# A change to a kernel

A Trainium2 kernel in raw Bass. Each change is traced through the code before it is run; then its result is given, and at the end why.

## The inputs

The reference program's inputs, by name, type and shape:

~~~text
L0_attn_x: float32 [8, 1024, 256]
L0_attn_W_in: float32 [256, 1024]
L0_attn_W_conv: float32 [512, 3]
L0_attn_W_x: float32 [512, 48]
L0_attn_W_dt: float32 [16, 512]
L0_attn_b_dt: float32 [512]
L0_attn_A_log: float32 [512, 16]
L0_attn_D_param: float32 [512]
L0_attn_W_out: float32 [512, 256]
L0_ffn_router_w: float32 [8, 256]
L0_ffn_wg: float32 [8, 256, 1024]
L0_ffn_wu: float32 [8, 256, 1024]
L0_ffn_wd: float32 [8, 1024, 256]
~~~

## The kernel

This version passes the check below. Parts that the changes do not touch are left out, as marked.

~~~python
from contextlib import ExitStack
import concourse.bass as bass
from concourse import mybir
F32 = mybir.dt.float32
F32R = mybir.dt.float32r
BF16 = mybir.dt.bfloat16
F16 = mybir.dt.float16
I32 = mybir.dt.int32
U32 = mybir.dt.uint32
U16 = mybir.dt.uint16
ACT = mybir.ActivationFunctionType
ALU = mybir.AluOpType
AX = mybir.AxisListType
P = 128
BATCH, SEQ, DM = 8, 1024, 256
TOK = BATCH * SEQ
DI, NST, RANK = 512, 16, 16
XD = RANK + 2 * NST
CL = 512
CHUNKS = TOK // CL
DT = DI // P
LT = CL // P
KD = DM // P
TILES = TOK // P
TG, TI = 4, TOK // P // 4
EPS = 1e-5
HIGH_BITS = -1 << 12
EXP_AND_LOG = "natural_log_exp_and_others"
NE, FF = 8, 1024
CAP = max(1, int(1.25 * TOK / NE))
LB = 2
N_TAPS = 3
GATE = [f"r{t}" for t in range(DT)]
FRONT = ["xd", "ud0", "ud1", "cT"] + [f"d{t}" for t in range(DT)]
RAW = [f"u{t}" for t in range(DT)]
# ... lines 36 to 45 stand in the diff
           "lg": (0, 57, 57, 61, 62)}
READ_AT = {"r0": 3, "r1": 5, "C0": 4, "C1": 11, "r2": 9, "r3": 14, "xd": 25, "cT": 27, "u0": 37, "d0": 29, "d1": 34,
           "d2": 37, "d3": 40, "u1": 45, "ud0": 48, "u2": 54, "xt0": 52, "xt1": 54, "ud1": 57, "u3": 63, "lg": 63}
BEFORE_TURN = ('C0', 'cT', 'd0', 'o1', 'r0', 'r3', 'u3', 'ud0', 'ud1')
O_BLOCKS = ((2, 3), (0, 1))
SLOTS = NST * DT
SUM_LATE_AT = 24
SEED_AT, ACC_READ_AT = (7, 9), (7, 9)
SILU_AT, EXP_AT, LN_AT, NORM_AT, GATE_AT = 19, (42, 46), (49, 50), (40, 44, 45, 47), {5: 1, 6: 0}
SMALL_AT, ADD_AT, DU_AT = 9, 15, 15
DBU = [n % 3 for n in range(NST - 1)] + [1]
DBU_BACK = [next(k for k in range(1, NST) if DBU[(n - k) % NST] == DBU[n]) for n in range(NST)]
CARRY_ORDER = [n - DBU_BACK[n] for n in range(3, NST)] + [(n - DBU_BACK[n]) % NST for n in range(3)]
CARRY_HELD = NST - 2
FIRST_DECAY_AT = 59
BG = 2
GROUPS = NST // BG
LEAD_FILLS = 12
LEAD_READS = 0
FIRST = [f"v{t}" for t in range(DT)]
FIRST_FILL_AT = {"v0": (0, 0, 0, 0, 0, 0, 2), "v1": (1, 0, 0, 0, 1, 2, 3), "v2": (0, 2, 2, 3, 3, 4, 5), "v3": (1, 5,
                 6, 6, 8, 8, 9), "r0": (0, 6, 11), "r1": (0, 11, 13), "r2": (1, 12, 14), "r3": (0, 16, 16), "xd":
                 (0, 20, 21, 22, 24), "u0": (1, 21, 22, 24, 27, 27, 28), "cT": (0, 28), "d0": (1, 32), "d1": (0,
                 32), "d2": (1, 33), "u1": (1, 38, 38, 40, 41, 42, 46), "d3": (0, 35), "ud0": (0, 46), "u2": (1, 46,
                 49, 50, 52, 52, 54), "ud1": (0, 51), "u3": (0, 55, 56, 59, 60, 61, 62)}
FIRST_READ_AT = {"r0": 12, "r1": 15, "r2": 16, "r3": 18, "xd": 27, "cT": 30, "u0": 31, "d0": 33, "d1": 35, "d2": 37,
                 "u1": 48, "d3": 39, "ud0": 51, "u2": 62, "ud1": 54, "u3": 63, "v0": 3, "v1": 4, "v2": 6, "v3": 13}
FIRST_SILU_AT, FIRST_EXP_AT, FIRST_LN_AT = 20, (42, 44), (47, 48)
class Stage:
    def __init__(self, c, parity, main, front, raw, close):
        self.c, self.parity, self.other = c, parity, 1 - parity
        self.main, self.front, self.raw, self.close = main, front, raw, close
        self.last = close and not main
        first = isinstance(c, int) and c == 0
        fill_at = {**FILL_AT, **FIRST_FILL_AT} if first else FILL_AT
        self.fill_at = dict(sorted(fill_at.items(), key=lambda x: x[1][1]))
        self.read_at = {**READ_AT, **FIRST_READ_AT} if first else READ_AT
        self.silu_at = FIRST_SILU_AT if first else SILU_AT
        self.exp_at, self.ln_at = (FIRST_EXP_AT, FIRST_LN_AT) if first else (EXP_AT, LN_AT)
        self.soft_order = sorted(self.exp_at + self.ln_at)
        self.fills = [n for n in self.fill_at if n in GATE and main or n in FRONT and front or n in RAW and raw
                      or n in (CLOSE_LAST if self.last else CLOSE) and close or n in FIRST]
    def base(self):
        first = LEAD_FILLS + len(FIRST) + len(GATE) + len(FRONT) + len(RAW)
        if not isinstance(self.c, int) or 1 <= self.c < CHUNKS - 1:
            return self.c * len(FILL_AT) + (first - len(FILL_AT))
        if self.c < 1:
            return LEAD_FILLS
        last = first + len(FILL_AT) * (CHUNKS - 2) - len(RAW)
        return last + (len(GATE) + len(CLOSE) if self.c == CHUNKS else 0)
    def nth_full(self, name):
        return self.base() + sorted(self.fills, key=lambda x: (self.fill_at[x][-1], x not in BEFORE_TURN)).index(name)
    def base_read(self):
        k = len(VECTOR_READ)
        if not isinstance(self.c, int):
            first = LEAD_READS + len(FIRST) + len(GATE) + len(FRONT) + len(RAW)
            return self.c * (len(FILL_AT) - k) + (first - len(FILL_AT) + k)
        return self.base() - (LEAD_FILLS - LEAD_READS) - max(0, self.c - 1) * k
    def nth_read(self, name):
        read = [x for x in self.fills if x not in VECTOR_READ]
        return self.base_read() + sorted(read, key=lambda x: self.read_at[x]).index(name)
    def wait_bank(self, pe, name, ring_read, rows_summed, scanned):
        same = [x for x in self.fills if self.fill_at[x][0] == self.fill_at[name][0]]
        k = same.index(name)
        if k and same[k - 1] in VECTOR_READ:
            pe.wait_ge(rows_summed, self.c * LT - (LB if same[k - 1] == "o0" else 0))
        else:
            wait_over(pe, ring_read, self.nth_read(same[k - 1]) + 1 if k else self.base_read())
        late = [x for x in same if self.fill_at[x][1] > EARLY_SLOT]
        if self.main and self.fill_at[name][0] == EARLY_BANK and late and name == late[0]:
            pe.wait_ge(scanned, self.c * SLOTS + EARLY_SLOT + 1)
    def early_bank_free(self):
        used = [x for x in self.fills if self.fill_at[x][0] == EARLY_BANK and x in self.read_at
                and self.read_at[x] <= EARLY_AT]
        return self.nth_read(max(used, key=lambda x: self.read_at[x])) + 1 if used else self.base_read()
    def da_bank_free(self, slot):
        return self.c * SLOTS + slot - (3 if slot == EARLY_SLOT + 2 else 1)
    def state_before(self, n, back):
        if n >= back:
            return (self.c * NST + (n - back), n - back, self.parity) if self.main else None
        before_ran = self.close
        return (self.c * NST + (n - back), n - back + NST, self.other) if before_ran else None
def over_chunks(eng, emit):
    emit(Stage(0, 0, True, True, True, False))
    for c in range(1, CHUNKS - 3):
        emit(Stage(c, c % 2, True, True, True, True))
    emit(Stage(CHUNKS - 3, 1, True, True, True, True))
    emit(Stage(CHUNKS - 2, 0, True, True, False, True))
    emit(Stage(CHUNKS - 1, 1, True, False, False, True))
    emit(Stage(CHUNKS, 0, False, False, False, True))
def wait_over(eng, semaphore, value):
    if not isinstance(value, int) or value > 0:
        eng.wait_ge(semaphore, value)
def attention(nc, a, dram, k, logits, ident):
    with ExitStack() as ctx:
# ... lines 141 to 168 left out
        yacc = [sb(f"yacc{i}", [P, LB, DI]) for i in range(2)]
# ... lines 170 to 197 left out
        acc_bank = [ctx.enter_context(nc.psum_tensor(f"acc{i}", [P, DT, P], F32)) for i in range(LB)]
# ... lines 199 to 220 left out
        ring_full = sem("ring_full")
        ring_read = sem("ring_read")
# ... lines 223 to 230 left out
        da_ready = sem("da_ready")
# ... lines 232 to 246 left out
        rows_measured = sem("rows_measured")
# ... lines 248 to 250 left out
        shift_ready = sem("shift_ready")
# ... lines 252 to 270 left out
        LEAD = ["e0", "e1", "e2", "e3", "xd", "ud0", "d0", "d1", "d2", "d3", "cT", "ud1"]
        acc_flat = [acc[:].rearrange("p t q -> p (t q)") for acc in acc_bank]
        lead_bank = {"e0": acc_flat[0], "e1": acc_flat[1], "e2": hd_bank, "e3": w2_bank, "xd": gen_bank[0],
                     "ud0": gen_bank[1], "d0": da_bank[0], "d1": da_bank[1], "d2": acc_flat[0], "d3": acc_flat[1],
                     "cT": hd_bank, "ud1": w2_bank}
# ... lines 276 to 282 left out
        def _(sp):
# ... lines 284 to 305 left out
            def chunk(s):
# ... lines 307 to 315 left out
                if s.main and s.front:
                    r3_full, next_column = value(s.nth_full("r3") + 1), value(c * HALF_PADDED + (HALF_PADDED + 1 + parity))
                if s.front:
                    xd_read = value(s.nth_read("xd") + 1)
                if s.close:
                    shifted = value(c)
                for g in range(GROUPS):
# ... lines 323 to 335 left out
                    if g == 6 and s.main:
                        if s.close:
                            sp.wait_ge(shift_ready, shifted)
# ... lines 339 to 352 left out
        def _(pool):
# ... lines 354 to 361 left out
            def chunk(s):
                c, parity, other = s.c, s.parity, s.other
                for n in range(NST):
                    if n in GATE_AT and s.close and not s.last:
                        half = GATE_AT[n]
                        if half == 1:
                            pool.wait_ge(gate_ready, c)
                            pool.wait_ge(acc_read, c * LB)
# ... lines 370 to 374 left out
                    if n == SMALL_AT and s.close and not s.last:
# ... lines 376 to 382 left out
                        nc.gpsimd.tensor_tensor(shift[:], minus_mean[:], rstd[:], ALU.mult).then_inc(shift_ready, 1)
# ... lines 384 to 429 left out
            def scale_last(h):
                rows = slice(O_BLOCKS[h][0], O_BLOCKS[h][0] + LB)
                before = CHUNKS - 1
                pool.wait_ge(moments_ready, before * LT + (h + 1) * LB)
# ... lines 434 to 440 left out
                nc.gpsimd.tensor_tensor(shift[:, rows], minus_mean[:, rows], rstd[:, rows], ALU.mult
                                        ).then_inc(shift_ready, 1)
# ... lines 443 to 446 left out
        def _(act):
# ... lines 448 to 465 left out
                half = slice(h * (DT // 2), (h + 1) * (DT // 2))
                for t in range(h * (DT // 2), (h + 1) * (DT // 2)):
                    act.wait_ge(lead_relu, t + 1)
                    nc.scalar.activation(tmp[:, t, :], lead_bank[f"d{t}"][:], ACT.Abs, bias=b_dt[:, t:t + 1]
                                         ).then_inc(lead_abs, 1)
                act.wait_ge(lead_abs, (h + 1) * (DT // 2))
                nc.scalar.activation(tmp[:, half, :], tmp[:, half, :], ACT.Exp, scale=-1.0).then_inc(soft_step, 1)
                act.wait_ge(soft_step, 2 * h + 1)
                nc.scalar.activation(tmp[:, half, :], tmp[:, half, :], ACT.Ln, bias=1.0).then_inc(soft_step, 1)
            act.wait_ge(ring_full, LEAD.index("ud1") + 1)
            nc.scalar.activation(yacc[0][:, 1, :], lead_bank["ud1"][:], ACT.Copy).then_inc(lead_evicted, 1)
            act.wait_ge(a_step, 2)
            def read_fill(s, name):
                c, other = s.c, s.other
                bank = gen_bank[s.fill_at[name][0]]
                act.wait_ge(ring_full, s.nth_full(name) + 1)
                what, j = name.rstrip("0123"), int(name[-1]) if name[-1].isdigit() else 0
                if what in ("u", "v"):
                    if j == 0:
                        act.wait_ge(u_ready, c + 2 if what == "u" else 1)
                    last = nc.scalar.activation(u_raw[:, j, :], bank[:], ACT.Copy)
                elif what == "r":
                    if j == 0:
                        act.wait_ge(delta_ready, c + 1)
                    last = nc.scalar.activation(tmp[:, j, :], bank[:], ACT.Copy)
                elif what == "xd":
                    act.wait_ge(b_stored, c * 16 + 16)
                    last = nc.scalar.activation(xdT[:], bank[0:XD, :], ACT.Copy)
                elif what == "ud":
                    last = nc.scalar.activation(yacc[other][:, j, :], bank[:], ACT.Copy)
                elif what == "cT":
                    if s.close:
                        act.wait_ge(summed, c * (NST * LB))
                        act.wait_ge(scaled, c * (NST * LB))
                    last = nc.scalar.activation(c_tok[other][:], bank[:, 0:LT * XD].rearrange(
                        "p (l n) -> p l n", l=LT), ACT.Copy)
                elif what == "d":
                    if j == 0:
                        act.wait_ge(gate_ready, c + 1)
                    nc.scalar.activation(tmp[:, j, :], bank[:], ACT.Abs, bias=b_dt[:, j:j + 1])
                    last = nc.scalar.activation(delta[other][:, j, :], bank[:], ACT.Relu, bias=b_dt[:, j:j + 1])
                elif what == "C":
                    last = nc.scalar.activation(yT[:, :, j * P:(j + 1) * P], bank[:].rearrange(
                        "p (t q) -> p t q", t=DT), ACT.Copy)
                elif what == "xt":
                    last = nc.scalar.activation(x1T[:, j, :], bank[:], ACT.Copy)
                else:
                    dst = logits[:, bass.ds((c - 1) * (LT * NE), LT * NE)]
                    last = nc.scalar.activation(dst, bank[:, 0:LT * NE], ACT.Copy)
                last.then_inc(ring_read, 1)
            def scale_state(state, i):
                index, n, parity = state
                act.wait_ge(w2_ready, index * LB + (i + 1))
                if not isinstance(index, int) or index >= 2:
                    act.wait_ge(acc_added, index * LB + (i - 3))
                nc.scalar.activation(hTC[(2 * n + i) % 4][:], w2_bank[:], ACT.Copy,
                                     scale=c_tok[parity][:, LB + i, RANK + NST + n:RANK + NST + n + 1]
                                     ).then_inc(scaled, 1)
            def chunk(s):
                c, parity, other = s.c, s.parity, s.other
                for slot in range(SLOTS):
                    n, t = slot // DT, slot % DT
                    if s.main:
                        if slot == 0:
                            act.wait_ge(delta_ready, c + 1)
                        if slot != EARLY_SLOT:
# ... lines 532 to 545 stand in the diff
                        nc.scalar.activation(yT[:, :, (LB + i) * P:(LB + i + 1) * P], acc_bank[i][:], ACT.Copy
                                             ).then_inc(acc_read, 1)
                    for name in s.fills:
                        if s.read_at.get(name) == slot:
                            read_fill(s, name)
                    if s.last and slot == READ_AT["C1"]:
                        act.wait_ge(top_shifted, 1)
                        nc.scalar.activation(tops["exps"], tops["shifted"], ACT.Exp).then_inc(top_exp, 1)
                    if slot == EARLY_AT and s.main:
                        en, et = EARLY_SLOT // DT, EARLY_SLOT % DT
                        wait_over(act, ring_read, s.early_bank_free())
                        nc.scalar.activation(gen_bank[EARLY_BANK][:], delta[parity][:, et, :], ACT.Exp,
                                             scale=a_neg[:, et, en:en + 1]).then_inc(da_ready, 1)
                    if slot == s.silu_at and s.main:
                        act.wait_ge(ring_read, s.nth_read("r3") + 1)
                        if s.front:
                            act.wait_ge(du_ready, c + 1)
                            act.wait_ge(seeded, c * LB + LB)
                            nc.scalar.activation(u[:], u_raw[:], ACT.Silu).then_inc(u_ready, 1)
                        wait_over(act, gated, c * 2)
                        nc.scalar.activation(gate[:], tmp[:], ACT.Silu).then_inc(gate_ready, 1)
                        nc.scalar.preload_act_table_set(EXP_AND_LOG)
                    if slot in s.exp_at and s.front:
                        h = s.exp_at.index(slot)
                        if h == 0:
                            act.wait_ge(ring_read, s.nth_read("d3") + 1)
                        half = slice(h * (DT // 2), (h + 1) * (DT // 2))
                        nc.scalar.activation(tmp[:, half, :], tmp[:, half, :], ACT.Exp, scale=-1.0
                                             ).then_inc(soft_step, 1)
                    if slot in s.ln_at and s.front:
                        h = s.ln_at.index(slot)
                        act.wait_ge(soft_step, c * 4 + (5 + s.soft_order.index(s.exp_at[h])))
                        half = slice(h * (DT // 2), (h + 1) * (DT // 2))
                        nc.scalar.activation(tmp[:, half, :], tmp[:, half, :], ACT.Ln, bias=1.0
                                             ).then_inc(soft_step, 1)
                    if slot == FIRST_DECAY_AT and s.front and parity == 0:
                        act.wait_ge(first_scaled, c // 2 + 1)
                        nc.scalar.activation(first_da[:], first_arg[:], ACT.Exp).then_inc(first_decay, 1)
                    if slot in NORM_AT and s.close and not s.last:
                        l = NORM_AT.index(slot)
                        if l == 0:
                            act.wait_ge(shift_ready, c)
                            wait_over(act, x1_stored, c * 32 - 32)
                        nc.scalar.activation(x1[:, l, :], resid[:, l, :], ACT.Identity, bias=shift[:, l:l + 1],
                                             scale=rstd[:, l:l + 1]).then_inc(x1_ready, 1)
            def close_last(h):
                first = O_BLOCKS[h][0]
                act.wait_ge(shift_ready, CHUNKS - 1 + h + 1)
                if h == 0:
                    act.wait_ge(x1_stored, (CHUNKS - 1) * 32)
                for l in O_BLOCKS[h]:
                    nc.scalar.activation(x1[:, l, :], resid[:, l, :], ACT.Identity, bias=shift[:, l:l + 1],
                                         scale=rstd[:, l:l + 1]).then_inc(x1_ready, 1)
                act.wait_ge(closing_turned, h + 1)
                nc.scalar.activation(x1T[:, :, first * P:(first + LB) * P], da_bank[h][:].rearrange(
                    "p (k q) -> p k q", k=KD), ACT.Copy).then_inc(closing_copied, 1)
            over_chunks(act, chunk)
            for h in range(len(O_BLOCKS)):
                close_last(h)
            act.wait_ge(closing_routed, 1)
            nc.scalar.activation(logits[:, (CHUNKS - 1) * LT * NE:CHUNKS * LT * NE], w2_bank[:, 0:LT * NE], ACT.Copy
                                 ).then_inc(ring_read, 1)
        @block.vector
        def _(dve):
            dve.wait_ge(consts_set, N_CONSTS)
# ... lines 611 to 617 left out
            nc.vector.tensor_tensor(k["earlier"][:], k["same_rows"][:], behind[:], ALU.mult).then_inc(table_step, 1)
# ... lines 619 to 639 left out
            dve.wait_ge(ring_full, LEAD.index("xd") + 1)
            nc.vector.tensor_copy(xdT[:], lead_bank["xd"][0:XD, :]).then_inc(lead_copied, 1)
# ... lines 642 to 645 left out
            dve.wait_ge(ring_full, LEAD.index("cT") + 1)
            nc.vector.tensor_copy(c_tok[0][:], lead_bank["cT"][:, 0:LT * XD].rearrange("p (l n) -> p l n", l=LT)
# ... lines 648 to 665 left out
            def add_state(s, state, l):
                index, n, parity = state
                dve.wait_ge(hd_ready, index * LB + (l + 1))
                if n == 0 and index == 0:
                    dve.wait_ge(lead_evicted, DT + 2)
                    dve.wait_ge(lead_copied, 2)
                elif n == 0:
                    dve.wait_ge(ring_read, s.base_read())
                else:
                    dve.wait_ge(summed, index * LB + (l - 1))
                nc.vector.scalar_tensor_tensor(
                    out=yacc[parity][:, l, :], in0=hd_bank[:],
                    scalar=c_tok[parity][:, l, RANK + NST + n:RANK + NST + n + 1],
                    in1=yacc[parity][:, l, :], op0=ALU.mult, op1=ALU.add).then_inc(summed, 1)
# ... lines 680 to 682 left out
                dve.wait_ge(ring_full, s.nth_full(name) + 1)
                wait_over(dve, x1_ready, c * LT - LT)
                for l in O_BLOCKS[int(name[1])]:
                    nc.vector.tensor_tensor(resid[:, l, :], gen_bank[s.fill_at[name][0]][:, l % 2 * DM:(l % 2 + 1) * DM],
                                            x_rows[:, l, :], ALU.add).then_inc(rows_summed, 1)
            def measure_rows(s, name):
                dve.wait_ge(rows_summed, s.c * LT - (LB if name == "o0" else 0))
                for l in O_BLOCKS[int(name[1])]:
                    nc.vector.bn_stats(stats[:, l, :], resid[:, l, :]).then_inc(rows_measured, 1)
            def aggregate_rows(s, name):
                for l in O_BLOCKS[int(name[1])]:
                    nc.vector.bn_aggr(mean_var[:, l, :], stats[:, l, :]).then_inc(moments_ready, 1)
            chain = [0]
            def link(*several):
                for ins in several:
                    chain[0] += 1
                    ins.then_inc(top_step, 1)
                dve.wait_ge(top_step, chain[0])
            def close_last(s):
                v, c = nc.vector, s.c
                scores = logits[:, 0:EARLY * NE].rearrange("p (t e) -> p t e", e=NE)
                dve.wait_ge(ring_read, Stage(CHUNKS - 1, 1, True, False, False, True).nth_read("lg") + 1)
                link(v.tensor_reduce(tops["row_max"], scores, AX.X, ALU.max))
                v.tensor_tensor(tops["shifted"], scores, tops["row_max"].to_broadcast([P, EARLY, NE]), ALU.subtract
                                ).then_inc(top_shifted, 1)
                dve.wait_ge(gate_ready, c)
                dve.wait_ge(acc_read, c * LB)
                late = slice(LB * P, LT * P)
                v.tensor_tensor(yT[:, :, late], yT[:, :, late], gate[:, :, late], ALU.mult).then_inc(gated, 1)
                dve.wait_ge(ring_read, s.nth_read("C1") + 1)
                early = slice(0, LB * P)
                v.tensor_tensor(yT[:, :, early], yT[:, :, early], gate[:, :, early], ALU.mult).then_inc(gated, 1)
                first_choice(v, link, tops, EARLY, k["first_wins"][:], scores)
                sum_rows(s, "o0")
                measure_rows(s, "o0")
                dve.wait_ge(rows_measured, c * LT - LB)
                dve.wait_ge(shift_ready, c - 1)
                aggregate_rows(s, "o0")
                dve.wait_ge(top_exp, 1)
                left_over(v, link, tops)
                sum_rows(s, "o1")
                measure_rows(s, "o1")
                dve.wait_ge(rows_measured, c * LT)
                aggregate_rows(s, "o1")
                second_choice(v, link, tops, EARLY, k["first_wins"][:])
                link(v.tensor_tensor(k["fw"][:, :, :, 0:TI - 1].rearrange("p g e i -> p i g e"),
                                     by_group(tops["equal"]), by_group(tops["key"]), ALU.add))
            def chunk(s):
                c, parity = s.c, s.parity
                for slot in range(SLOTS):
                    n, t = slot // DT, slot % DT
                    if s.main:
                        dve.wait_ge(da_ready, c * 64 + DA_ORDER.index(slot) + 1)
                        if t == 0:
                            if parity == 0:
                                dve.wait_ge(dbu_ready, c * NST + n + 1)
                            else:
                                dve.wait_ge(folded, (c - 1) // 2 * NST + n + 1)
                            done = n - DBU_BACK[n]
                            if done >= 0 or s.close:
                                dve.wait_ge(w2_ready, c * (NST * LB) + LB * done + LB)
                            if done >= 0 and parity == 0:
                                dve.wait_ge(carried, c * (NST // 2) + CARRY_ORDER.index(done) + 1)
                            if done < 0 and parity == 1:
                                dve.wait_ge(carried, c * (NST // 2) + (CARRY_ORDER.index(done + NST) + 1 - NST // 2))
# ... lines 748 to 766 stand in the diff
                        measure_rows(s, "o1")
                    if slot == SUM_LATE_AT + 1 and s.close and not s.last:
                        dve.wait_ge(rows_measured, c * LT)
                        aggregate_rows(s, "o1")
            over_chunks(dve, chunk)
            close_last(Stage(CHUNKS, 0, False, False, False, True))
        @block.tensor
        def _(pe):
            pe.wait_ge(xt_loaded, 16)
            pe.wait_ge(w_loaded, 16)
            for t in range(DT):
                for k in range(KD):
                    last = nc.tensor.matmul(lead_bank[f"e{t}"][:], w_staging[:, k, t * P:(t + 1) * P],
                                            xT[:, k, N_TAPS - 1:N_TAPS - 1 + CL], start=k == 0, stop=k == KD - 1)
                last.then_inc(ring_full, 1)
            pe.wait_ge(weights_in, N_WEIGHTS * 16)
            for t in range(DT):
                if t < DT - 1:
                    pe.wait_ge(lead_u, t + 1)
                else:
                    pe.wait_ge(u_ready, 1)
                last = nc.tensor.matmul(lead_bank["xd"][0:XD, :], w_x[:, t, :], u[:, t, :], start=t == 0, stop=t == DT - 1)
            last.then_inc(ring_full, 1)
            pe.wait_ge(diag_ready, DT)
            def lead_ud(j):
                for t in range(DT):
                    last = nc.tensor.matmul(lead_bank[f"ud{j}"][:, t * P:(t + 1) * P], u[:, t, j * P:(j + 1) * P],
                                            diag_d[:, t, :], start=True, stop=True)
                last.then_inc(ring_full, 1)
            lead_ud(0)
            pe.wait_ge(lead_copied, 1)
            for t in range(DT):
                nc.tensor.matmul(lead_bank[f"d{t}"][:], w_dt[:, t * P:(t + 1) * P], xdT[0:RANK, :], start=True, stop=True
                                 ).then_inc(ring_full, 1)
            for l in range(LT):
                last = nc.tensor.matmul(lead_bank["cT"][:, l * XD:(l + 1) * XD], xdT[:, l * P:(l + 1) * P],
                                        ident[0:XD, 0:XD], start=True, stop=True)
            last.then_inc(ring_full, 1)
            lead_ud(1)
            pe.wait_ge(late_in, N_LATE * 16)
            pe.wait_ge(taps_ready, N_TAPS)
            def fill(s, name, part):
                c, other = s.c, s.other
                bank = gen_bank[s.fill_at[name][0]]
                parts = len(s.fill_at[name]) - 1
                if part == 0:
                    s.wait_bank(pe, name, ring_read, rows_summed, scanned)
                what, j = name.rstrip("0123"), int(name[-1]) if name[-1].isdigit() else 0
                if what in ("u", "v"):
                    if j == 0 and part == 0:
                        pe.wait_ge(xt_loaded, c * 16 + 48 if what == "u" else 32)
                    if name == "v1" and part == 0:
                        pe.wait_ge(lead_evicted, DT + 1)
                    tap, k = part // KD, part % KD
                    last = nc.tensor.matmul(bank[:], w_u[:, tap, k, j * P:(j + 1) * P], xT[:, k, tap:tap + CL],
                                            start=part == 0, stop=part == parts - 1)
                elif what == "r":
                    if j == 0 and part == 0:
                        pe.wait_ge(xr_loaded, c * 16 + 16)
                    last = nc.tensor.matmul(bank[:], w_r[:, part, j * P:(j + 1) * P], xT_r[:, part, :], start=part == 0,
                                            stop=part == KD - 1)
                elif what == "xd":
                    if part == 0:
                        pe.wait_ge(u_ready, c + 2)
                    last = nc.tensor.matmul(bank[0:XD, :], w_x[:, part, :], u[:, part, :], start=part == 0,
                                            stop=part == DT - 1)
                elif what == "cT":
                    pe.wait_ge(ring_read, s.nth_read("xd") + 1)
# ... lines 835 to 841 left out
                        last = nc.tensor.matmul(bank[:, t * P:(t + 1) * P], u[:, t, j * P:(j + 1) * P],
                                                diag_d[:, t, :], start=True, stop=True)
                elif what == "C":
                    pe.wait_ge(summed, c * (NST * LB) + (j - 1))
                    for t in range(DT):
                        last = nc.tensor.transpose(bank[:, t * P:(t + 1) * P], yacc[other][:, j, t * P:(t + 1) * P],
                                                   ident[:])
                elif what == "o":
                    if part == 0:
                        pe.wait_ge(gated, c * 2 + (j - 1))
                    for l, t in [(l, t) for l in O_BLOCKS[j] for t in range(DT)][2 * part:2 * part + 2]:
                        last = nc.tensor.matmul(bank[:, l % 2 * DM:(l % 2 + 1) * DM], yT[:, t, l * P:(l + 1) * P],
                                                w_out[:, t, :], start=t == 0, stop=t == DT - 1)
                elif what == "xt":
                    if j == 0:
                        pe.wait_ge(x1_ready, c * LT)
                    for l in range(LT):
                        last = nc.tensor.transpose(bank[:, l * P:(l + 1) * P], x1[:, l, j * P:(j + 1) * P], ident[:])
                else:
                    if part == 0:
                        pe.wait_ge(ring_read, s.nth_read("xt1") + 1)
                    for k in range(KD):
                        last = nc.tensor.matmul(bank[:, part * NE:(part + 1) * NE], x1T[:, k, part * P:(part + 1) * P],
                                                w_rt[:, k, :], start=k == 0, stop=k == KD - 1)
                if part == parts - 1:
                    last.then_inc(ring_full, 1)
            def turn(state, l):
                index, n, _ = state
                if l < LB:
                    wait_over(pe, summed, index * LB + l)
                    bank, done = hd_bank, hd_ready
                else:
                    wait_over(pe, scaled, index * LB + (l - LB))
                    bank, done = w2_bank, w2_ready
                for t in range(DT):
                    last = nc.tensor.transpose(bank[:, t * P:(t + 1) * P], hst[DBU[n]][:, t, l * P:(l + 1) * P],
                                               ident[:])
                last.then_inc(done, 1)
            def accumulate(state, i):
                index, n, _ = state
                pe.wait_ge(scaled, index * LB + (i + 1))
                for t in range(DT):
                    last = nc.tensor.matmul(acc_bank[i][:, t, :], hTC[(2 * n + i) % 4][:, t * P:(t + 1) * P], ident[:],
                                            start=False, stop=n == NST - 1, is_transpose=True, skip_group_check=True)
                last.then_inc(acc_added, 1)
            def seed(s, i):
                c = s.c
                pe.wait_ge(u_ready, c + 1)
                if s.close:
                    pe.wait_ge(acc_read, c * LB + (i - 1))
                for t in range(DT):
                    last = nc.tensor.matmul(acc_bank[i][:, t, :], diag_d[:, t, :], u[:, t, (LB + i) * P:(LB + i + 1) * P],
                                            start=t == 0, stop=False, skip_group_check=True)
                last.then_inc(seeded, 1)
            def chunk(s):
                c = s.c
                for slot in range(SLOTS):
                    n, q = slot // DT, slot % DT
                    one, two = s.state_before(n, 1), s.state_before(n, 2)
                    for name in s.fills:
                        if name in BEFORE_TURN:
                            for part in [k for k, at in enumerate(s.fill_at[name][1:]) if at == slot]:
                                fill(s, name, part)
                    if slot == DT and c == 0:
                        pe.wait_ge(lead_evicted, DT + 2)
                        pe.wait_ge(lead_copied, 2)
# ... lines 908 to 914 stand in the diff
                        seed(s, SEED_AT.index(slot))
                    for name in s.fills:
                        if name not in BEFORE_TURN:
                            for part in [k for k, at in enumerate(s.fill_at[name][1:]) if at == slot]:
                                fill(s, name, part)
            def close_last(h):
                first = O_BLOCKS[h][0]
                pe.wait_ge(x1_ready, (CHUNKS - 1) * LT + (h + 1) * LB)
                for kk in range(KD):
                    for i in range(LB):
                        last = nc.tensor.transpose(da_bank[h][:, (kk * LB + i) * P:(kk * LB + i + 1) * P],
                                                   x1[:, first + i, kk * P:(kk + 1) * P], ident[:])
                last.then_inc(closing_turned, 1)
                pe.wait_ge(closing_copied, h + 1)
                for l in O_BLOCKS[h]:
                    for kk in range(KD):
                        last = nc.tensor.matmul(w2_bank[:, l * NE:(l + 1) * NE], x1T[:, kk, l * P:(l + 1) * P],
                                                w_rt[:, kk, :], start=kk == 0, stop=kk == KD - 1)
                if h == len(O_BLOCKS) - 1:
                    last.then_inc(closing_routed, 1)
            over_chunks(pe, chunk)
            for h in range(len(O_BLOCKS)):
                close_last(h)
def make_ident(nc, ident):
    with nc.semaphore("ident_step") as ident_step, nc.Block() as block:
        @block.gpsimd
        def _(pool):
            nc.gpsimd.memset(ident[:], 0.0).then_inc(ident_step, 1)
            pool.wait_ge(ident_step, 1)
            nc.gpsimd.affine_select(out=ident[:], in_=ident[:], compare_op=ALU.not_equal, fill=1.0, base=0,
                                    pattern=[[-1, P]], channel_multiplier=1).then_inc(ident_step, 1)
            pool.wait_ge(ident_step, 2)
ST = CAP // P
SJ = 2
JT = ST // SJ
CHUNK = ((0, 4), (4, 3), (7, 3))
UNITS = (2, 4, 5)
JC = len(CHUNK)
FT_ = FF // P
NS = JC * FT_
WIDE = 4 * P
LAG, HS = 3, 6
PIECE = 2 * KD * P
PIECES = FT_ + FT_ // 2
NV = 5
QT = TILES // 8
PREPARE_AT = {1: (0, 1), 2: (2, 3), 3: (4, 5), 5: (6, 7), 6: (8, 9), 7: (10, 11), 9: (12, 13)}
LIST_AT = {6: (0, 1), 7: (2, 3), 8: (4, 5), 10: (6, 7)}
READ_LIST_AT = 11
TURN_AT = {16: 0, 17: 1, 18: 2}
LATE_TURN_AT = {1: 3, 2: 4}
FIRST_TURN_AT = {1: 2, 2: 3, 3: 4}
EVICT_AT = {LAG + FT_ * (j + 1): j for j in range(JC - 1)}
EVICT_LAST_AT = LAG - 1
G = 4
NG = TILES // G
ROW_BUFFERS = 14
IN_LIST, FREE_ROWS = 5, 2
ON_ACT = [3] * NG
FIRST_NORM_AT, NORM_LAG = 5, 4
MEASURE_OWN_AT = {15: 0, 22: 1}
OWN_NORM_AT = 21
LAST = NE - 1
def weight_buffers(nc, ctx):
    def sb(name, shape, dt=F32):
        return ctx.enter_context(nc.sbuf_tensor(name, shape, dt))
# ... lines 981 to 1039 left out
def route(nc, a, k, w, logits, ident):
    with ExitStack() as ctx:
# ... lines 1042 to 1047 left out
        tops.update({name: sb(f"last_{name}", [P, LT, 1])[:] for name in TOP_THIN})
        same_expert, same_rows = k["same_expert"], k["same_rows"]
        minus_half_same, earlier = k["minus_half_same"], k["earlier"]
# ... lines 1051 to 1070 left out
        slot = sb("slot", [P, 4 * P], U16)
        bank = ctx.enter_context(nc.psum_tensor("flip", [P, 4 * P], F32))
        total = ctx.enter_context(nc.psum_tensor("total", [P, 3], F32))
        before = [ctx.enter_context(nc.psum_tensor(f"before{i}", [P, 1], F32)) for i in range(2)]
# ... lines 1075 to 1178 left out
        def _(dve):
# ... lines 1180 to 1263 left out
            link(v.tensor_scalar(slot[:], bank[:], float(P - 1), None, ALU.add))
            def flat(t):
                return t[:].rearrange("p g e i -> p (g e i)")
            mark(v.tensor_scalar(flat(k["low"]), slot[:], P - 1, None, ALU.bitwise_and))
            link(v.tensor_scalar(flat(k["high"]), slot[:], 7, None, ALU.logical_shift_right))
def experts(nc, a, k, w, dram, ident, out):
    with ExitStack() as ctx:
# ... lines 1271 to 1360 left out
        shift_ready = sem("shift_ready2")
# ... lines 1362 to 1412 left out
        def _(pool):
# ... lines 1414 to 1443 left out
            def root(k):
# ... lines 1445 to 1453 left out
                nc.gpsimd.tensor_tensor(pair_shift[k][:], pair_minus_mean[k][:], pair_rstd[k][:], ALU.mult
                                        ).then_inc(shift_ready, 1)
                normalise(2 * k)
                normalise(2 * k + 1)
            def normalise(i):
                pool.wait_ge(shift_ready, i // 2 + 1)
# ... lines 1460 to 1708 left out
        def _(act):
# ... lines 1710 to 1738 left out
            def normalise(i):
                act.wait_ge(shift_ready, i // 2 + 1)
# ... lines 1741 to 1792 left out
        def _(pe):
# ... lines 1794 to 1807 left out
            def turn(e, u):
                pe.wait_ge(gathered[u], (e + 1) * (SJ * 16))
                if u == 0:
                    pe.wait_ge(token_ready, e + 1)
                if u >= 2:
                    pe.wait_ge(tr_read, e * JT + u - 1)
                for kk in range(KD):
                    for s in range(SJ):
                        last = nc.tensor.transpose(tr_bank[u % 2][:, kk, s * P:(s + 1) * P],
                                                   xg[:, u * SJ + s, kk * P:(kk + 1) * P], ident[:])
                last.then_inc(tr_full, 1)
# ... lines 1819 to 1851 left out
            def expert(e, par, kind):
                if kind == "start":
                    make_list(0, range(8), True)
                    for u in range(UNITS[0]):
                        turn(0, u)
                    return
                late = FIRST_TURN_AT if kind == "mid0" else LATE_TURN_AT
                for n in range(NS):
# ... lines 1860 to 1862 left out
                    if n in late:
                        turn(e, late[n])
# ... lines 1865 to 1870 left out
                    if n in TURN_AT:
                        turn(e + 1, TURN_AT[n])
# ... lines 1873 to 1876 left out
def build(nc, a, out):
    with ExitStack() as ctx:
# ... lines 1879 to 1890 left out
        k.update({
# ... lines 1892 to 1925 left out
~~~

## The check

Each version is built for the chip and then run in the instruction-level simulator with its race detector on. The run must end, and the outputs must be finite and agree with the reference within bounds. A version can fail by a data race, a semaphore race, a deadlock, NaN or inf, wrong values, a read of memory that it has not written, or a refusal by the build. The simulator fills memory that was never written with NaN and refuses most reads of bytes that still belong to an earlier tile.

## Change 1, to the kernel above

~~~diff
--- before.py
+++ after.py
@@ -36,10 +36,15 @@
 CLOSE = ["C0", "C1", "o0", "o1", "xt0", "xt1", "lg"]
 CLOSE_LAST = CLOSE[:4]
 VECTOR_READ = ("o0", "o1")
-EARLY_SLOT, EARLY_AT, EARLY_BANK, EARLY_STATE = 20, 16, 1, 4
+EARLY_SLOT, EARLY_AT, EARLY_BANK, EARLY_STATE = 20, 15, 1, 4
+SUM_AT = {4 * n + 2 * l + 1: (n, l) for n in range(16) for l in range(2) if n != EARLY_STATE + 1}
+SUM_AT.update({17: SUM_AT.pop(15), 18: SUM_AT[17]})
+TURN_ORDER = {n: ((0,), (2,), (1,), (3,)) for n in range(16)}
+TURN_ORDER[EARLY_STATE] = ((2,), (), (0,), (3, 1))
+TURN_ORDER[EARLY_STATE + 1] = ((0,), (1,), (2,), (3,))
 DA_ORDER = sorted(range(64), key=lambda slot: EARLY_AT + 0.5 if slot == EARLY_SLOT else slot)
 FILL_AT = {"r0": (0, 0, 1), "r1": (1, 1, 4), "C0": (0, 3), "r2": (0, 6, 7), "C1": (1, 8), "r3": (1, 11, 11),
-           "o0": (0, 14, 16, 17, 18), "o1": (1, 21, 21, 22, 23), "xd": (0, 21, 23, 23, 23), "cT": (0, 26),
+           "o0": (0, 15, 16, 17, 18), "o1": (1, 21, 21, 22, 23), "xd": (0, 21, 23, 23, 23), "cT": (0, 26),
            "u0": (1, 27, 29, 30, 31, 33, 34), "d0": (0, 28), "d1": (0, 30), "d2": (0, 35),
            "u1": (1, 37, 39, 40, 40, 41, 43), "d3": (0, 37), "u2": (1, 45, 45, 46, 50, 50, 50), "ud0": (0, 46),
            "xt0": (0, 49), "xt1": (0, 52), "u3": (1, 54, 56, 57, 59, 60, 61), "ud1": (0, 55),
@@ -532,14 +537,14 @@
                             wait_over(act, scanned, s.da_bank_free(slot))
                             nc.scalar.activation(da_bank[t % 2][:], delta[parity][:, t, :], ACT.Exp,
                                                  scale=a_neg[:, t, n:n + 1]).then_inc(da_ready, 1)
-                    if t == 3 and s.state_before(n, 1) is not None:
+                    if t == (0 if n == EARLY_STATE else 1) and s.state_before(n, 2) is not None:
+                        scale_state(s.state_before(n, 2), 1)
+                    if t == (2 if n == EARLY_STATE else 3) and s.state_before(n, 1) is not None:
                         if n == 1 and c == 0:
                             act.wait_ge(lead_copied, 2)
                         elif n == 1:
                             act.wait_ge(ring_read, s.base_read())
                         scale_state(s.state_before(n, 1), 0)
-                    if t == 1 and s.state_before(n, 2) is not None:
-                        scale_state(s.state_before(n, 2), 1)
                     if slot in ACC_READ_AT and s.close:
                         i = ACC_READ_AT.index(slot)
                         act.wait_ge(acc_added, c * (NST * LB) + (i - 1))
@@ -748,19 +753,19 @@
                         decay = gen_bank[EARLY_BANK] if slot == EARLY_SLOT else da_bank[t % 2]
                         nc.vector.tensor_tensor_scan(hst[DBU[n]][:, t, :], decay[:], dbu[DBU[n]][:, t, :],
                                                      0.0, ALU.mult, ALU.add).then_inc(scanned, 1)
-                    if t % 2 == 1 and n != EARLY_STATE + 1 and s.state_before(n, 1) is not None:
-                        add_state(s, s.state_before(n, 1), t // 2)
+                    if slot in SUM_AT and s.state_before(SUM_AT[slot][0], 1) is not None:
+                        add_state(s, s.state_before(SUM_AT[slot][0], 1), SUM_AT[slot][1])
                     if slot == EARLY_SLOT:
                         if s.main:
                             add_state(s, s.state_before(n, 1), 0)
                         if s.close and not s.last:
                             sum_rows(s, "o0")
                             measure_rows(s, "o0")
+                            dve.wait_ge(rows_measured, c * LT - LB)
+                            wait_over(dve, shift_ready, c - 1)
                         if s.main:
                             add_state(s, s.state_before(n, 1), 1)
                         if s.close and not s.last:
-                            dve.wait_ge(rows_measured, c * LT - LB)
-                            wait_over(dve, shift_ready, c - 1)
                             aggregate_rows(s, "o0")
                     if slot == SUM_LATE_AT and s.close and not s.last:
                         sum_rows(s, "o1")
@@ -908,7 +913,8 @@
                     if q == 0 and one is not None:
                         pe.wait_ge(scanned, one[0] * DT + DT)
                     if one is not None:
-                        turn(one, ((0, 1, 2, 3) if n == EARLY_STATE + 1 else (0, 2, 1, 3))[q])
+                        for l in TURN_ORDER[n][q]:
+                            turn(one, l)
                     if q % 2 == 1 and two is not None:
                         accumulate(two, q // 2)
                     if slot in SEED_AT and s.main:
~~~

### Trace

1. The hunks, in order.
   - Constants: `EARLY_AT` goes 16 to 15. `SUM_AT` and `TURN_ORDER` are new. `o0` starts its fill of `gen_bank[0]` at slot 15, not 14. `DA_ORDER` follows `EARLY_AT`.
   - ACT: `scale_state(two, 1)` moves before `scale_state(one, 0)`. For n=4 they run at t=0 and t=2 instead of t=1 and t=3 (`w2_bank`, `hTC`, `scaled`).
   - DVE: `add_state` goes by `SUM_AT` (`hd_bank`, `yacc`, `summed`). The waits on `rows_measured` and `shift_ready` move before the second add at slot 20.
   - PE: `turn` goes by `TURN_ORDER` (`hd_bank`, `w2_bank`, `hd_ready`, `w2_ready`).

2. `SUM_AT` by hand. The comprehension gives 13:(3,0), 15:(3,1), 17:(4,0), 19:(4,1), and nothing for n=5. In the update's literal, `SUM_AT.pop(15)` yields (3,1) and `SUM_AT[17]` still yields (4,0). The result is 17:(3,1), 18:(4,0), 19:(4,1). Each add runs once and in state order, so the `summed` counts stay in step.

3. Does the new turn order deadlock against ACT and DVE around n=4 in chunk 0? State 3 has index 3.
   - PE slot 16 turns l=2 and waits `scaled >= 6`. The sixth increment is `scale_state(state 2, 1)`, now at ACT slot 16. It needs `w2_ready >= 6`, from PE slot 15 (n=3, q=3, l=3), and `acc_added >= 2`, from state 0.
   - PE slot 18 turns l=0 and waits `summed >= 6`. That is (3,1), at DVE slot 17, which waits `hd_ready >= 6` from PE slot 14.
   - ACT slot 18 scales state 3, i=0. It waits `w2_ready >= 7` (PE slot 16) and `acc_added >= 3` (PE slot 13).
   - PE slot 19 turns l=3 with `scaled >= 7` (ACT slot 18), then l=1 with `summed >= 7` (DVE slot 18).
   - DVE slot 19 waits `hd_ready >= 8`, from that last turn.
   Every wait looks back to an instruction that can be reached, so there is no cycle.

4. n=5. PE turns l=0,1,2,3 at slots 20 to 23, as before. DVE does both adds of state 4 at slot 20. The second waits on `hd_ready` from PE slot 21. Before that turn, PE issues the `o1` part, whose `wait_bank` needs `scanned >= c*64+21`. The scan of slot 20 precedes the adds on DVE, so this is met. The moved `shift_ready >= c-1` concerns the preceding chunk's value, and `rows_measured >= c*4-2` is met by `measure_rows` just above. This closes.

5. `accumulate` and `hTC`. At n=4, PE slot 17 accumulates state 2, i=0 with `scaled >= 5`, and slot 19 takes i=1 with `scaled >= 6`. Both increments come earlier. The ACT order in `scaled` is state 2 i=0, state 2 i=1, state 3 i=0, which still matches `index * LB + i + 1`.

6. `o0` at slot 15 in a middle stage. Bank 0 holds r0, C0, r2, o0. `wait_bank` waits for the read of r2 (slot 9). The last slot of `o0` stays 18, so `nth_full` is unchanged.

7. `DA_ORDER` and the early decay. Slot 20 now sorts at 15.5, between 15 and 16. ACT emits it in slot 15 after the exponential of slot 15, so the `da_ready` count agrees with DVE's index.

8. The early decay writes `gen_bank[1]`. Is the bank free at ACT slot 15 in a middle stage? Its wait comes from `early_bank_free`, which takes fills of bank 1 with `read_at <= EARLY_AT`. In bank 1 those are r1 (read 5), C1 (11) and r3 (14). The next is o1, filled at 21. The wait covers r3's read, so the bank is free.

9. Stage 0 uses other tables: `FIRST_FILL_AT` and `FIRST_READ_AT`. Bank 1 there holds v1 (filled 0 to 3, read 4), v3 (filled 5 to 9, read 13), and `"r2": (1, 12, 14)` with `"r2": 16` as its read. Before the change, `read_at <= 16` included r2. ACT read r2 in slot 16 and then waited for that read before writing the decay. With 15, the filter leaves v1 and v3, so the maximum is v3. Read order is v0, v1, v2, r0, v3, r1, r2, so the wait is satisfied at v3's read, and r2's bank is not protected.

10. Does anything else order the ACT write at slot 15 with PE's r2 matmuls at slots 12 and 14? ACT slot 15 also reads r1, waiting on `ring_full` for r1. The full order by last slot is v3 (9), r0 (11), r1 (13), r2 (14), so that stops before r2. The `scale_state` at slot 15 (state 2, i=0) waits `w2_ready >= 5`, the l=2 turn of PE slot 13. r2's second part is issued in slot 14, after the turn, since r2 is not in `BEFORE_TURN`. The `scanned` waits lead to DVE scans, which need states' decays and not r2. So nothing puts r2's second matmul before the ACT write.

11. In the other direction, PE slot 14 issues turn l=1 (waits on `summed`) and then the r2 part. `wait_bank` applies at part 0 only and asks for v3's read. Nothing there waits for the `da_ready` of the early decay. The two engines write the same bank, all partitions and columns, with no order. The Trainium skill's PSUM page says two engines on one bank and quadrant at once is a collision, and that software must guard by bank.

12. Even in a lucky order the data is lost. If r2 finishes first, the decay overwrites it before ACT's slot 16 copy into `tmp[:, 2, :]`. If the last r2 matmul comes later, it disturbs the decay that DVE scans at slot 20. The wrong gate or state would follow, but the unordered pair is met in stage 0 before any output comparison.

13. Forecast: the turn and sum rework closes by its counts. The first-stage tables do not fit `EARLY_AT = 15`. The PE write of r2 and the ACT write of the early decay on `gen_bank[1]` are unordered on every schedule, and the race detector should report that first. Wrong values rank second.

Verdict before the run: it fails with a data race (chance of passing: 3 in 100).

### Result

The version failed with a data race.

~~~text
PsumBankConflict: PSUM bank conflict (core 0): Activation WRITE(gen1) and the earlier PE WRITE(gen1) both use PSUM bank 7, partitions 0-31, and nothing orders them: the earlier instruction is PE instruction #122 and engine Activation is only synchronized with PE instructions through #117.
Prior Instruction I-11605 :  PE Matmult out=[dt.float32@gen1_set:[[512, 128], [1, 512]]] in=[dt.float32@xT_r_set+512:[[1024, 128], [1, 512]], dt.float32@w_r_set+768:[[1024, 128], [1, 128]]] start_tensor_calc=False stop_tensor_calc=True tile_size=(128, 128) tile_position=(0, 0)  update:S[ring_full]++1
Current Instruction I-2010 : ACT Activation wait:S[ring_read]>=5 out=[dt.float32@gen1_set:[[512, 128], [1, 512]]] in=[dt.float32@delta0_set:[[2048, 128], [1, 512]], 0, dt.float32@a_neg_set+5:[[64, 128], [1, 1]], 0] func=ActivationFunctionType.Exp  update:S[da_ready]++1
~~~

## Trying a fix

Step 9 found this fault. ACT instruction I-2010 waits `ring_read` >= 5, v3's read; PE instruction #122, I-11605, is r2's second matmul, outside ACT's coverage through #117. The repair must put r2's read before the decay; reading it at 15 also brings it into `early_bank_free`.

~~~diff
--- before.py
+++ after.py
@@ -74,5 +74,5 @@
                  32), "d2": (1, 33), "u1": (1, 38, 38, 40, 41, 42, 46), "d3": (0, 35), "ud0": (0, 46), "u2": (1, 46,
                  49, 50, 52, 52, 54), "ud1": (0, 51), "u3": (0, 55, 56, 59, 60, 61, 62)}
-FIRST_READ_AT = {"r0": 12, "r1": 15, "r2": 16, "r3": 18, "xd": 27, "cT": 30, "u0": 31, "d0": 33, "d1": 35, "d2": 37,
+FIRST_READ_AT = {"r0": 12, "r1": 15, "r2": 15, "r3": 18, "xd": 27, "cT": 30, "u0": 31, "d0": 33, "d1": 35, "d2": 37,
                  "u1": 48, "d3": 39, "ud0": 51, "u2": 62, "ud1": 54, "u3": 63, "v0": 3, "v1": 4, "v2": 6, "v3": 13}
 FIRST_SILU_AT, FIRST_EXP_AT, FIRST_LN_AT = 20, (42, 44), (47, 48)
~~~

ACT slot 15 now reads r1, then r2, before the decay, whose wait becomes `ring_read` >= 7. The tie keeps fill order, so every `nth_read` number stays. PE ends r2 at slot 14; its turn there needs only the add of DVE slot 13, so no cycle appears. The main risk is a hidden fault in the new turn order: state 3's l=1 follows `w2_ready`, but the add at DVE slot 19 covers that read of `hst`. Chance of passing: 88 in 100.

The patched version passed the check.

The run confirms that reading r2 at slot 15 closes the fault; the patched version was not run on a chip. The patch cures it and keeps the whole change. It gives up nothing that was safe: the early decay in stage 0 again waits until r2 is filled and copied, as it did before the change. Another place would be the decay's slot in stage 0 alone, kept at 16.

## Why change 1 failed

The rule is that the early decay may write `gen_bank[1]` only after ACT has read the bank's last earlier fill. The wait that should keep it comes from `early_bank_free`, which counts a fill only if its read slot is at most `EARLY_AT`. Before the change r2 just met that limit in stage 0, and ACT's read stood ahead of the decay in the same slot. With `EARLY_AT` at 15, r2's read at slot 16 drops out of the filter and comes after the decay in ACT's order. A chip would be harmed (not run), as steps 11 and 12 set out.

The trace in hindsight. The forecast of a data race was right. Step 9 decided it, by noticing that stage 0 uses `FIRST_READ_AT`. Step 10 rightly excludes the other possible orderings, and step 11 identifies the pair. The patched version keeps `SUM_AT`, `TURN_ORDER`, the scale order and the two moved waits of steps 2 to 5, so its pass settles that these do not fail the check. The data loss in step 12 belongs to the same fault; that loss was not run.

To carry over. When a slot constant moves that also serves as the filter for which earlier reads a wait covers, rerun the filter on every table it meets, including the first-stage overrides, and check that the last user of the bank before the write is still selected.
